# A change to a kernel

A Trainium2 kernel in raw Bass. Each change is traced through the code before it is run; then its result is given, and at the end why.

## The inputs

From the reference program:

~~~python
kernel_name = 'mk_flamingo_gated_d4_seqx_r8_f4e1b5'
~~~

The reference program's inputs, by name, type and shape:

~~~text
x: float32 [128, 64, 128]
ctx_1024: float32 [128, 64, 128]
mask_1x1xSxS2_ik0: int32 [1, 1, 64, 64]
mask_BxS2_bf0: bool [128, 64]
g_xattn: float32 [4]
g_ffn: float32 [4]
L0_ffn_in_proj_w: float32 [384, 128]
L0_ffn_in_proj_b: float32 [384]
L0_ffn_out_proj_w: float32 [128, 128]
L0_ffn_out_proj_b: float32 [128]
L0_ffn_ln1_g: float32 [128]
L0_ffn_ln1_b: float32 [128]
L0_ffn_ln2_g: float32 [128]
L0_ffn_ln2_b: float32 [128]
L0_ffn_wg: float32 [128, 8]
L0_ffn_w1: float32 [8, 128, 512]
L0_ffn_b1: float32 [8, 512]
L0_ffn_w2: float32 [8, 512, 128]
L0_ffn_b2: float32 [8, 128]
L1_xattn_w_sim: float32 [384]
L1_xattn_b_sim: float32 [1]
L1_xattn_W_qv: float32 [512, 128]
L1_xattn_b_qv: float32 [128]
L1_ffn_Wg: float32 [16, 128]
L1_ffn_W1: float32 [16, 128, 128]
L1_ffn_b1: float32 [16, 128]
L1_ffn_W2: float32 [16, 128, 128]
L1_ffn_b2: float32 [16, 128]
L1_ffn_W3: float32 [16, 128, 128]
L1_ffn_b3: float32 [16, 128]
L2_xattn_w_q: float32 [128, 128]
L2_xattn_b_q: float32 [128]
L2_xattn_w_k: float32 [128, 128]
L2_xattn_b_k: float32 [128]
L2_xattn_w_v: float32 [128, 128]
L2_xattn_b_v: float32 [128]
L2_xattn_w_o: float32 [128, 128]
L2_xattn_b_o: float32 [128]
L2_ffn_gamma: float32 [128]
L2_ffn_beta: float32 [128]
L2_ffn_router_w: float32 [8, 128]
L2_ffn_W1: float32 [8, 128, 512]
L2_ffn_W2: float32 [8, 512, 128]
L3_xattn_Wq: float32 [128, 128]
L3_xattn_bq: float32 [128]
L3_xattn_Wk: float32 [128, 128]
L3_xattn_bk: float32 [128]
L3_xattn_Wv: float32 [128, 128]
L3_xattn_bv: float32 [128]
L3_xattn_Wo: float32 [128, 128]
L3_xattn_bo: float32 [128]
L3_xattn_ln1_g: float32 [128]
L3_xattn_ln1_b: float32 [128]
L3_xattn_W1: float32 [128, 512]
L3_xattn_b1: float32 [512]
L3_xattn_W2: float32 [512, 128]
L3_xattn_b2: float32 [128]
L3_xattn_ln2_g: float32 [128]
L3_xattn_ln2_b: float32 [128]
L3_ffn_Wq: float32 [128, 128]
L3_ffn_routers: float32 [255, 128]
L3_ffn_leaf_keys: float32 [256, 128]
L3_ffn_leaf_values: float32 [256, 128]
L3_ffn_Wout_w: float32 [128, 128]
L3_ffn_Wout_b: float32 [128]
~~~

## The kernel

This version passes the check below. Parts that the changes do not touch are left out, as marked.

~~~python
from contextlib import ExitStack
import numpy as np
import concourse.bass as bass
from concourse import mybir
F32 = mybir.dt.float32
F32R = mybir.dt.float32r
U8 = mybir.dt.uint8
I32 = mybir.dt.int32
BF16 = mybir.dt.bfloat16
ALU = mybir.AluOpType
ACT = mybir.ActivationFunctionType
AX = mybir.AxisListType
P = 128
B, S, D = 128, 64, 128
TOKENS = B * S
TILES = TOKENS // P
G = 4
GROUPS = TILES // G
N = G * P
BG = N // S
# ... lines 21 to 27 left out
HEADS, HD = 16, 8
L2_E, L2_H, L2_TEMP = 8, 512, 1.5
FFN = 512
LEAVES = 256
BIG = 3.4028234e38
DROP = -1e30
def reuse(eng, sem, value):
    if not (isinstance(value, int) and value <= 0):
        eng.wait_ge(sem, value)
# ... lines 37 to 70 left out
class Chip:
    def __init__(self, nc, ctx, dram):
        self.nc, self.dram = nc, dram
        self.x_all = ctx.enter_context(nc.sbuf_tensor("x_all", [P, TILES, D], F32))
        self.ident = ctx.enter_context(nc.sbuf_tensor("ident", [P, P], F32))
        self.tanh_g = ctx.enter_context(nc.sbuf_tensor("tanh_g", [P, 8], F32))
        self.neg_half = ctx.enter_context(nc.sbuf_tensor("neg_half", [P, G], F32))
        self.passed = {e: ctx.enter_context(nc.semaphore(f"passed_{e}")) for e in ("v", "pool", "act", "pe")}
        self.scores = ctx.enter_context(nc.psum_tensor("scores", [P, 2, 1024], F32))
        self.bank = [self.scores[:, k // 2, k % 2 * 512:(k % 2 + 1) * 512] for k in range(4)]
        self.bank += [ctx.enter_context(nc.psum_tensor(f"bank{k}", [P, 512], F32)) for k in range(4, 8)]
class Phase:
    def __init__(self, chip, name):
        self.chip, self.nc, self.name = chip, chip.nc, name
# ... lines 85 to 92 left out
    def sem(self, what):
        self.sems.append(self.nc.alloc_semaphore(f"{self.name}_{what}"))
        return self.sems[-1]
    def sb(self, what, shape, dt=F32):
        return self.ctx.enter_context(self.nc.sbuf_tensor(f"{self.name}_{what}", shape, dt))
# ... lines 98 to 110 left out
        self.chip = ph.chip
# ... lines 112 to 125 left out
    def pool_rstd(self, pool, i):
        wait_apart(pool, self.var_done, i * G + G, self.chip.passed["pool"])
        pool.tensor_scalar(self.var_eps[:, :], self.mv[:, :, 1], LN_EPS, None, ALU.add).then_inc(self.eps_added, 1)
        pool.wait_ge(self.eps_added, i + 1)
        pool.tensor_tensor(self.rstd[:, :], self.var_eps[:, :], self.chip.neg_half[:, :], ALU.pow)\
            .then_inc(self.rstd_done, 1)
# ... lines 132 to 146 left out
def transposes(pe, bank, tiles, ident):
    for t, src in enumerate(tiles):
        done = pe.transpose(bank[:, t * P:(t + 1) * P], src, ident[:, :])
    return done
# ... lines 151 to 170 left out
    nc, dram, x_all, bank = chip.nc, chip.dram, chip.x_all, chip.bank
# ... lines 172 to 186 left out
        tanh_g = chip.tanh_g[:, 0:1]
# ... lines 188 to 237 left out
def l0_attention(chip, y1_all, logits, ahead):
    nc, dram, x_all, bank, ident = chip.nc, chip.dram, chip.x_all, chip.bank, chip.ident
    H, HD0 = L0_HEADS, L0_HD
    scale = HD0 ** -0.5
    with Phase(chip, "l0att") as ph:
        ln0, ln1 = LayerNorm(ph, "ln0"), LayerNorm(ph, "ln1")
        wqkv, wo = ph.sb("wqkv", [P, 3 * D]), ph.sb("wo", [P, D])
        b_cols, bq_scaled, k_bias = ph.sb("b_cols", [P, 3]), ph.sb("bq_scaled", [P, 1]), ph.sb("k_bias", [P, H])
        of_head, bv, bo = ph.sb("of_head", [P, H]), ph.sb("bv", [P, D]), ph.sb("bo", [P, D])
        ln_g, ln_b, wg = ph.sb("ln_g", [P, D]), ph.sb("ln_b", [P, D]), ph.sb("wg", [P, L0_E])
        z, z_t = ph.sb("z", [P, 2, G, D]), ph.sb("z_t", [P, 2, N])
        q_t, k_heads, val = ph.sb("q_t", [P, 2, N]), ph.sb("k_heads", [P, 2, G, H, P]), ph.sb("val", [P, 2, G, D])
        neg_top, sums, share = ph.sb("neg_top", [P, G, H]), ph.sb("sums", [P, G, H]), ph.sb("share", [P, G, H])
        probs, probs_t = ph.sb("probs", [P, G, H, P]), ph.sb("probs_t", [P, 2, H, P])
        o_t, residual = ph.sb("o_t", [P, 2, N]), ph.sb("residual", [P, 2, G, D])
# ... lines 253 to 257 left out
        z_done, z_turned, z_t_done = ph.sem("z"), ph.sem("z_turned"), ph.sem("z_t")
        k_made, q_made, v_made = ph.sem("k_made"), ph.sem("q_made"), ph.sem("v_made")
        k_out, q_out, v_out = ph.sem("k_out"), ph.sem("q_out"), ph.sem("v_out")
        scored, topped, exped = ph.sem("scored"), ph.sem("topped"), ph.sem("exped")
        share_done, shared, p_turned, p_t_done = ph.sem("share"), ph.sem("shared"), ph.sem("p_turned"), ph.sem("p_t")
        o_made, o_t_done, proj_done = ph.sem("o_made"), ph.sem("o_t"), ph.sem("proj")
# ... lines 264 to 269 left out
        row = lambda ap: ap[:, :].unsqueeze(1).to_broadcast([P, G, D])
# ... lines 271 to 280 left out
        with nc.Block() as block:
# ... lines 282 to 293 left out
            def _(pool):
# ... lines 295 to 308 left out
                def shift(i, h):
                    pool.wait_ge(gained, i + 1)
                    reuse(pool, y1_turned, i - 1)
                    reuse(pool, y1_kept, i - 1)
                    pool.tensor_tensor(y1[:, h], normed[:, :, :], row(ln_b), ALU.add).then_inc(y1_done, 1)
# ... lines 314 to 328 left out
            def _(pe):
                pe.wait_ge(w_in, 9 * DMA)
                def turn_z(i, h):
                    pe.wait_ge(z_done, i * G + G)
                    reuse(pe, k_out, i * H)
                    transposes(pe, bank[6], [z[:, h, t, :] for t in range(G)], ident).then_inc(z_turned, 1)
# ... lines 335 to 339 left out
                def make_v(i, h):
# ... lines 341 to 345 left out
                def scores(i, h, t):
                    if t == 0:
                        pe.wait_ge(q_out, i + 1)
                        pe.wait_ge(k_out, (i + 1) * H)
                    reuse(pe, exped, (i * G + t - 1) * H)
                    pe.matmul(bank[t % 2][:, :], q_t[:, h, t * P:(t + 1) * P],
                              k_heads[:, h, t].rearrange("p n m -> p (n m)"), start=True, stop=True).then_inc(scored, 1)
                def turn(i, t):
# ... lines 354 to 356 left out
                def values(i, h, t):
                    pe.wait_ge(p_t_done, i * G + t + 1)
                    if t == 0:
                        pe.wait_ge(v_out, i + 1)
                        reuse(pe, o_t_done, i)
                    for n in range(H):
                        mm = pe.matmul(bank[4][n * HD0:(n + 1) * HD0, t * P:(t + 1) * P],
                                       val[:, h, t, n * HD0:(n + 1) * HD0], probs_t[:, t % 2, n, :],
                                       start=True, stop=True)
                    mm.then_inc(o_made, 1)
                def project(i, h):
                    pe.wait_ge(o_t_done, i + 1)
                    reuse(pe, res_done, i)
                    for t in range(G):
                        mm = pe.matmul(bank[5][:, t * D:(t + 1) * D], o_t[:, h, t * P:(t + 1) * P], wo[:, :],
                                       start=True, stop=True)
                    mm.then_inc(proj_done, 1)
# ... lines 374 to 400 left out
            def _(act):
                act.wait_ge(w_in, 9 * DMA)
                act.wait_ge(consts_done, 2)
                def z_out(i, h):
                    act.wait_ge(z_turned, i + 1)
                    act.activation(z_t[:, h], bank[6][:, :], ACT.Identity).then_inc(z_t_done, 1)
# ... lines 407 to 410 left out
                def k_parts(i, h):
# ... lines 412 to 416 left out
                def exp(i, t):
                    act.wait_ge(topped, i * G + t + 1)
                    reuse(act, p_turned, (i - 1) * G + t + 1)
                    for n in range(H):
                        act.activation(probs[:, t, n, :], bank[t % 2][:, n * P:(n + 1) * P], ACT.Exp,
                                       bias=neg_top[:, t, n:n + 1], accum_out=sums[:, t, n:n + 1]).then_inc(exped, 1)
# ... lines 423 to 427 left out
                def o_out(i, h):
# ... lines 429 to 455 left out
            def _(v):
# ... lines 457 to 465 left out
                def value_rows(i, h):
                    v.wait_ge(v_made, i + 1)
                    reuse(v, o_made, (i - 1) * G)
                    v.tensor_tensor(val[:, h], bank[7][:, :].rearrange("p (t d) -> p t d", t=G), row(bv), ALU.add)\
                        .then_inc(v_out, 1)
# ... lines 471 to 517 left out
def l0_route(chip, logits, weight, ahead, w12, b12):
    nc, dram, bank = chip.nc, chip.dram, chip.bank
    E, C = L0_E, L0_FF // P
    with Phase(chip, "l0route") as ph:
# ... lines 522 to 527 left out
        shifted, exps = ph.sb("shifted", [P, TILES, E]), ph.sb("exps", [P, TILES, E])
# ... lines 529 to 607 left out
def l0_experts(chip, y1_all, weight, w12, b12):
    nc, dram, x_all, bank, ident = chip.nc, chip.dram, chip.x_all, chip.bank, chip.ident
    E = L0_E
    with Phase(chip, "l0moe") as ph:
# ... lines 612 to 623 left out
        tanh_g = chip.tanh_g[:, 4:5]
        row = lambda ap: ap[:, :].unsqueeze(1).to_broadcast([P, G, D])
# ... lines 626 to 744 left out
def l1_mix(chip, ahead):
    nc, dram, x_all, bank, ident = chip.nc, chip.dram, chip.x_all, chip.bank, chip.ident
    with Phase(chip, "l1mix") as ph:
# ... lines 748 to 765 left out
        scored, topped, shifted, exped = ph.sem("scored"), ph.sem("topped"), ph.sem("shifted"), ph.sem("exped")
# ... lines 767 to 779 left out
        tanh_g = chip.tanh_g[:, 1:2]
        tiles = lambda ap: ap.rearrange("p (t d) -> p t d", t=G)
        with nc.Block() as block:
# ... lines 783 to 911 left out
            def _(v):
                v.wait_ge(w_in, 5 * DMA)
                v.wait_ge(zeroed, 1)
                scores = bank[1][:, 0:G * S].rearrange("p (t s) -> p t s", t=G)
# ... lines 916 to 1002 left out
def l1_ffn(chip, ahead):
    nc, dram, x_all, bank, ident = chip.nc, chip.dram, chip.x_all, chip.bank, chip.ident
    E, EG, PER = L1_E, L1_GROUPS, L1_E // L1_GROUPS
    with Phase(chip, "l1ffn") as ph:
# ... lines 1007 to 1009 left out
        earlier = ph.sb("earlier", [P, EG, EG])
# ... lines 1011 to 1021 left out
        K = 4
        act1, act3, hid = ph.sb("act1", [P, K, N]), ph.sb("act3", [P, K, N]), ph.sb("hid", [P, K, N])
        bias, acc = ph.sb("bias", [P, G, D]), ph.sb("acc", [P, G, D])
        w_in, ones_set = ph.sem("w_in"), ph.sem("ones_set")
        z_done, z_turned, z_t_done = ph.sem("z"), ph.sem("z_turned"), ph.sem("z_t")
# ... lines 1027 to 1034 left out
        tanh_g = chip.tanh_g[:, 5:6]
        PARTS = (5 + 2 * G, 6 + 2 * G, 7)
        STEPS = sum(PARTS)
        with nc.Block() as block:
# ... lines 1039 to 1074 left out
            def _(pe):
                pe.wait_ge(w_in, 5 * DMA)
                ahead.wait(pe)
                def turn(i, h):
# ... lines 1079 to 1140 left out
            def _(act):
# ... lines 1142 to 1146 left out
                def z_out(i, h):
                    act.wait_ge(z_turned, i + 1)
                    reuse(act, gated, i)
                    act.activation(z_t[:, :], bank[0][:, :], ACT.Identity).then_inc(z_t_done, 1)
                    act.activation(z_high[:, h], bank[0][:, :], ACT.Identity).then_inc(z_high_done, 1)
# ... lines 1152 to 1155 left out
                def weights_out(i, h):
                    act.wait_ge(w_turned, i + 1)
                    act.activation(w_t[:, h], bank[0][0:E, :], ACT.Identity).then_inc(w_t_done, 1)
# ... lines 1159 to 1185 left out
            def _(v):
# ... lines 1187 to 1281 left out
                def add_output(i, h, e):
# ... lines 1283 to 1304 left out
class Gathered:
    def __init__(self, ph, chip, picks):
        self.chip, self.picks = chip, picks
        self.rows = ph.sb("gathered", [P, 2, G, picks.K, D])
        self.landed, self.joined = [ph.sem("gathered0"), ph.sem("gathered1")], ph.sem("joined")
    def pool_gather(self, pool, i, parts):
        K = self.picks.K
# ... lines 1312 to 1319 left out
    def vector(self, v, i):
        K, x = self.picks.K, self.chip.x_all
        v.wait_ge(self.landed[i % 2], (i // 2 + 1) * K * G * DMA)
        for k in range(K):
            for t in range(G):
                n = i * G + t
                if k:
                    v.wait_ge(self.joined, i * K * G + (k - 1) * G + t + 1)
                v.scalar_tensor_tensor(out=x[:, n, :], in0=self.rows[:, i % 2, t, k, :],
                                       scalar=self.picks.share[:, k, n:n + 1], in1=x[:, n, :],
                                       op0=ALU.mult, op1=ALU.add).then_inc(self.joined, 1)
        v.wait_ge(self.joined, (i + 1) * K * G)
class AsItIs:
    def __init__(self, ph, chip):
        pass
    def pool_gather(self, pool, i, parts):
        pass
    def vector(self, v, i):
# ... lines 1338 to 1359 stand in the diff
        q_out, k_out, v_out = ph.sem("q_out"), ph.sem("k_out"), ph.sem("v_out")
        scored, topped, shifted, exped = ph.sem("scored"), ph.sem("topped"), ph.sem("shifted"), ph.sem("exped")
        p_turned, p_t_done, pv_done = ph.sem("p_turned"), ph.sem("p_t"), ph.sem("pv")
        rsum_done, o_done = ph.sem("rsum"), ph.sem("o")
# ... lines 1364 to 1376 stand in the diff
                do(i, *more)
        def tile(n, do):
            if 0 <= n < TILES:
                do(n)
        with nc.Block() as block:
            @block.sync
            def _(sp):
# ... lines 1384 to 1386 left out
                sp.dma_start(of_head[:, :], dram["of_head"]).then_inc(w_in, DMA)
# ... lines 1388 to 1395 left out
            def _(pool):
                pool.memset(v_blocks[:, :, :, :, :], 0.0).then_inc(blocks_set, 1)
                pool.wait_ge(blocks_set, 1)
                for j2 in range(2):
                    pool.memset(v_blocks[half_rows(j2), :, :, :, 2 * HD + j2], 1.0).then_inc(blocks_set, 1)
                pool.wait_ge(blocks_set, 3)
                parts = G * joined.picks.K if joins is not AsItIs else 0
                def gather(i, which):
                    joined.pool_gather(pool, i, range(which * parts // G, (which + 1) * parts // G))
                def slot(n, i, s):
# ... lines 1406 to 1452 stand in the diff
                                           ctx_t[:, i % 2, tb * S:(tb + 1) * S],
# ... lines 1454 to 1474 stand in the diff
                    for half in range(2):
# ... lines 1476 to 1520 stand in the diff
                    act.activation(z_t[:, :], bank[7][:, :], ACT.Identity).then_inc(z_t_done, 1)
                def k_parts(i, which):
                    if which.start == 0:
                        act.wait_ge(k_made, i + 1)
                        reuse(act, scored, (i - 1) * G)
                    for j in which:
                        act.activation(k_heads[:, i % 2, :, j, :], bank[7][:, :].rearrange("p (t k) -> p t k", k=S),
                                       ACT.Identity, bias=k_bias[:, j:j + 1], scale=of_head[:, j:j + 1])\
                            .then_inc(k_out, 1)
                def q_parts(i):
                    act.wait_ge(q_made, i + 1)
                    reuse(act, scored, (i - 1) * G)
                    act.activation(q_t[:, i % 2], bank[7][:, :], ACT.Identity, bias=q_bias[:, 0:1], scale=scale)\
                        .then_inc(q_out, 1)
                def exp(n):
# ... lines 1536 to 1564 stand in the diff
                v.wait_ge(w_in, 9 * DMA)
# ... lines 1566 to 1573 stand in the diff
                def apply(i):
# ... lines 1575 to 1589 stand in the diff
                    v.wait_ge(scored, n + 1)
                    v.tensor_reduce(peak, raw, AX.X, ALU.max).then_inc(topped, 1)
                    reuse(v, p_turned, (n - R + 1) * 2)
                    v.wait_ge(topped, n + 1)
                    v.tensor_tensor(probs[:, n % R], raw, peak.unsqueeze(2).to_broadcast([P, HEADS, S]), ALU.subtract)\
                        .then_inc(shifted, 1)
# ... lines 1596 to 1602 stand in the diff
                    v.tensor_tensor(o[:, 2 * pair:2 * pair + 2, :].rearrange("p t (a j d) -> p (t a) j d", a=HP, j=2),
                                    pv[:, :, 0:2 * HD].rearrange("p a (j d) -> p a j d", j=2),
                                    rsum[:, pair].unsqueeze(3).to_broadcast([P, 2 * HP, 2, HD]), ALU.mult)\
                        .then_inc(o_done, 1)
# ... lines 1607 to 1634 stand in the diff
        self.mask, self.flags = ph.sb("mask", [S, S], I32), ph.sb("flags", [S, S])
        self.drop, self.twice = ph.sb("drop", [P, S], BF16), ph.sb("twice", [P, 2, S], BF16)
        self.mask_in, self.steps = ph.sem("mask_in"), ph.sem("mask_steps")
    def load(self, sp):
        sp.dma_start(self.mask[:, :], self.chip.dram["l2_mask"]).then_inc(self.mask_in, DMA)
    def vector_setup(self, v):
        v.wait_ge(self.mask_in, DMA)
        v.memset(self.drop[:, :], 0.0).then_inc(self.steps, 1)
        v.memset(self.twice[:, :, :], 0.0).then_inc(self.steps, 1)
        v.tensor_copy(self.flags[:, :], self.mask[:, :]).then_inc(self.steps, 1)
        v.wait_ge(self.steps, 3)
        for b in range(2):
            v.tensor_copy(self.twice[0:S, b, :], self.chip.ident[0:S, 0:S]).then_inc(self.steps, 1)
        v.tensor_scalar(self.drop[0:S, :], self.flags[:, :], 0.0, DROP, ALU.is_equal, ALU.mult).then_inc(self.steps, 1)
    def ready(self, pe):
# ... lines 1650 to 1656 stand in the diff
    def __init__(self, ph, chip):
        self.chip = chip
        self.mask, self.flags = ph.sb("mask", [P, TILES * S], U8), ph.sb("flags", [P, TILES])
        self.mask_rows, self.drop = ph.sb("mask_rows", [2, TILES * S], U8), ph.sb("drop", [P, TILES, S], BF16)
        self.half_f, self.half = ph.sb("half_f", [2, P]), ph.sb("half", [P, P], BF16)
        self.dead = ph.sb("dead", [P, TILES])
        self.mask_in, self.steps, self.nan_steps = ph.sem("mask_in"), ph.sem("mask_steps"), ph.sem("nan_steps")
    def load(self, sp):
        sp.dma_start(self.mask_rows[:, :], self.chip.dram["l3_mask_rows"]).then_inc(self.mask_in, DMA)
        sp.dma_start(self.half_f[:, :], self.chip.dram["tile_half"]).then_inc(self.mask_in, DMA)
        sp.dma_start(self.mask[:, :], self.chip.dram["l3_mask"]).then_inc(self.mask_in, DMA)
    def vector_setup(self, v):
        v.wait_ge(self.mask_in, 3 * DMA)
        v.memset(self.half[:, :], 0.0).then_inc(self.steps, 1)
        v.memset(self.drop[:, :, :], 0.0).then_inc(self.steps, 1)
        v.wait_ge(self.steps, 2)
        v.tensor_copy(self.half[0:2, :], self.half_f[:, :]).then_inc(self.steps, 1)
        v.tensor_scalar(self.drop[0:2, :, :].rearrange("b t k -> b (t k)"), self.mask_rows[:, :], 1.0, DROP,
                        ALU.min, ALU.mult).then_inc(self.steps, 1)
        v.tensor_reduce(self.flags[:, :], self.mask[:, :].rearrange("p (t k) -> p t k", k=S), AX.X, ALU.min)\
            .then_inc(self.nan_steps, 1)
        v.wait_ge(self.nan_steps, 1)
        v.tensor_scalar(self.flags[:, :], self.flags[:, :], BIG, BIG, ALU.mult, ALU.mult).then_inc(self.nan_steps, 1)
        v.wait_ge(self.nan_steps, 2)
        v.tensor_tensor(self.dead[:, :], self.flags[:, :], self.flags[:, :], ALU.subtract).then_inc(self.nan_steps, 1)
        v.wait_ge(self.nan_steps, 3)
# ... lines 1683 to 1689 stand in the diff
    def __init__(self, ph, chip, bias):
        self.chip, self.bias, self.x_done = chip, bias, ph.sem("x")
    def load(self, sp):
        pass
# ... lines 1694 to 1699 left out
    def pool_rstd(self, pool, i):
        pass
    def pool(self, pool, i):
        pass
    def out_free(self, v, uses):
        reuse(v, self.x_done, uses)
    def vector_output(self, v, i, out, projected, proj_out):
        v.tensor_tensor(out, projected, self.bias[:, :].unsqueeze(1).to_broadcast([P, G, D]), ALU.add)\
            .then_inc(proj_out, 1)
        v.wait_ge(proj_out, i + 1)
    def vector(self, v, i, out, tanh_g):
        x = self.chip.x_all
        v.scalar_tensor_tensor(out=group_of(x, i), in0=out, scalar=tanh_g, in1=group_of(x, i),
                               op0=ALU.mult, op1=ALU.add).then_inc(self.x_done, 1)
class Picks:
    def __init__(self, chip, ctx, name, picks, experts, tiles):
        nc, sb = chip.nc, lambda what, shape, dt=F32: ctx.enter_context(nc.sbuf_tensor(f"{name}_{what}", shape, dt))
# ... lines 1717 to 1723 left out
def l2_ffn(chip, ahead, picks):
    nc, dram, x_all, bank, ident = chip.nc, chip.dram, chip.x_all, chip.bank, chip.ident
    E, C, K, NT, STRIDE = L2_E, L2_H // P, picks.K, picks.NT, picks.stride
    T = 4 * G
# ... lines 1728 to 1730 left out
    with Phase(chip, "l2ffn") as ph:
# ... lines 1732 to 1740 left out
        best, place, shifted = ph.sb("best", [P, T]), ph.sb("place", [P, T, E]), ph.sb("shifted", [P, T, E])
# ... lines 1742 to 1746 left out
        past, tile_e, before = ph.sb("past", [P, NT, E]), ph.sb("tile_e", [P, NT]), ph.sb("before", [P, NT])
# ... lines 1748 to 1754 left out
        z_turned, z_t_done, gated = ph.sem("z_turned"), ph.sem("z_t"), ph.sem("gated")
# ... lines 1756 to 1762 left out
        tanh_g = chip.tanh_g[:, 6:7]
# ... lines 1764 to 1768 left out
        with nc.Block() as block:
            @block.sync
            def _(sp):
# ... lines 1772 to 1785 left out
                sp.wait_ge(scattered, K * TILES * DMA)
# ... lines 1787 to 1833 left out
            def _(pe):
                pe.wait_ge(w_in, CONSTS * DMA)
                pe.wait_ge(filled, 5)
                def turn_z(i):
                    pe.wait_ge(z_done, i * G + G)
                    reuse(pe, z_t_done, i)
                    transposes(pe, bank[0], [z[:, i * G + t, :] for t in range(G)], ident).then_inc(z_turned, 1)
                def router(i):
                    pe.wait_ge(z_t_done, i + 1)
# ... lines 1843 to 1866 left out
                def turn(q):
# ... lines 1868 to 2116 left out
class NormToY:
    def __init__(self, ph, chip, out_bias, y_all):
        self.chip, self.out_bias, self.y_all = chip, out_bias, y_all
        self.ln = LayerNorm(ph, "ln1")
        self.gain, self.bias = ph.sb("ln1_g", [P, D]), ph.sb("ln1_b", [P, D])
# ... lines 2122 to 2136 left out
    def pool_rstd(self, pool, i):
        self.ln.pool_rstd(pool, i)
    def pool(self, pool, i):
        pool.wait_ge(self.normed_done, i * G + G)
        pool.tensor_tensor(self.normed[:, :, :], self.normed[:, :, :], self.row(self.gain), ALU.mult)\
            .then_inc(self.gained, 1)
        pool.wait_ge(self.gained, i + 1)
        pool.tensor_tensor(group_of(self.y_all, i), self.normed[:, :, :], self.row(self.bias), ALU.add)\
            .then_inc(self.y_done, 1)
    def out_free(self, v, uses):
        reuse(v, self.normed_done, uses * G)
    def vector_output(self, v, i, out, projected, proj_out):
        v.wait_ge(self.res_done, i + 1)
        v.tensor_tensor(out, projected, self.residual[:, :, :], ALU.add).then_inc(proj_out, 1)
        wait_apart(v, proj_out, i + 1, self.chip.passed["v"])
        self.ln.vector_stats(v, i, lambda t: out[:, t, :])
    def vector(self, v, i, out, tanh_g):
        reuse(v, self.y_done, i)
        self.ln.vector_apply(v, i, lambda t: out[:, t, :], self.normed, self.normed_done)
def l3_mlp(chip, y_all):
    nc, dram, x_all, bank, ident = chip.nc, chip.dram, chip.x_all, chip.bank, chip.ident
    C = FFN // P
    with Phase(chip, "l3mlp") as ph:
# ... lines 2160 to 2171 left out
        tanh_g = chip.tanh_g[:, 3:4]
        row = lambda ap: ap[:, :].unsqueeze(1).to_broadcast([P, G, D])
# ... lines 2174 to 2282 left out
def l3_tree(chip):
    nc, dram, x_all, bank, ident = chip.nc, chip.dram, chip.x_all, chip.bank, chip.ident
    NODES, C = LEAVES - 1, LEAVES // P
    with Phase(chip, "l3tree") as ph:
        ln = LayerNorm(ph, "ln")
        wq, rt, vt, wo = ph.sb("wq", [P, D]), ph.sb("rt", [P, NODES]), ph.sb("vt", [P, LEAVES]), ph.sb("wo", [P, D])
        wr, vo, bo = ph.sb("wr", [P, LEAVES]), ph.sb("vo", [P, C, D]), ph.sb("bo", [P, D])
# ... lines 2290 to 2293 left out
        z_done, z_turned, z_t_done = ph.sem("z"), ph.sem("z_turned"), ph.sem("z_t")
# ... lines 2295 to 2299 left out
        tanh_g = chip.tanh_g[:, 7:8]
        DEPTH = LEAVES.bit_length() - 1
        STEPS = 2 * DEPTH
        with nc.Block() as block:
            @block.sync
            def _(sp):
# ... lines 2306 to 2311 left out
                for h in range(2):
                    sp.wait_ge(stored[h], loads(GROUPS - 2 + h, h))
# ... lines 2314 to 2320 left out
            def _(pe):
# ... lines 2322 to 2328 left out
                def turn_z(i, h):
                    pe.wait_ge(z_done, i * G + G)
                    reuse(pe, z_t_done, i)
                    transposes(pe, bank[0], [z[:, h, t, :] for t in range(G)], ident).then_inc(z_turned, 1)
                def node_scores(i, h):
                    pe.wait_ge(z_t_done, i + 1)
# ... lines 2335 to 2365 left out
            def _(act):
                def z_out(i, h):
                    act.wait_ge(z_turned, i + 1)
                    reuse(act, gated, (i - 1) * 2)
                    act.activation(z_t[:, h], bank[0][:, :], ACT.Identity).then_inc(z_t_done, 1)
# ... lines 2371 to 2377 left out
                def leaves_out(i):
                    reuse(act, summed, i)
                    for c in range(C):
                        act.wait_ge(lp_turned, i * C + c + 1)
                        act.activation(lp_t[:, c], bank[3 + c][:, :], ACT.Identity).then_inc(lp_t_done, 1)
# ... lines 2383 to 2391 left out
            def _(v):
# ... lines 2393 to 2418 left out
                def output(i, h):
                    v.wait_ge(summed, i + 1)
                    reuse(v, x_done, i)
                    v.tensor_tensor(out[:, :, :], bank[5][:, :].rearrange("p (t d) -> p t d", t=G),
                                    bo[:, :].unsqueeze(1).to_broadcast([P, G, D]), ALU.add).then_inc(biased, 1)
# ... lines 2424 to 2438 left out
def build(nc, dram):
    with ExitStack() as ctx:
        chip = Chip(nc, ctx, dram)
# ... lines 2442 to 2462 left out
        with nc.sbuf_tensor("y_all", [P, TILES, D], F32) as y_all:
            cross_attention(chip, "l3", 3, PaddingMask, lambda ph, c, bias: NormToY(ph, c, bias, y_all),
                            lambda ph, c: Gathered(ph, c, picks))
            l3_mlp(chip, y_all)
        l3_tree(chip)
# ... lines 2468 to 2474 stand in the diff
    out = {
        "x": i["x"].reshape(TOKENS, D),
        "ctx": i["ctx_1024"].reshape(TOKENS, D),
        "ctx_t": i["ctx_1024"].reshape(TOKENS, D).T,
        "g_xattn": rows(i["g_xattn"]),
        "g_ffn": rows(i["g_ffn"]),
        "ident": np.eye(P, dtype=np.float32),
# ... lines 2482 to 2501 left out
        "l1_wqv": i["L1_xattn_W_qv"].reshape(4, D, D).transpose(1, 0, 2),
        "l1_bqv": rows(i["L1_xattn_b_qv"]),
        "l1_wg": i["L1_ffn_Wg"].T,
        "l1_w1": i["L1_ffn_W1"].transpose(2, 0, 1),
        "l1_w3": i["L1_ffn_W3"].transpose(2, 0, 1),
        "l1_w2": i["L1_ffn_W2"].transpose(2, 0, 1),
        "l1_b1": i["L1_ffn_b1"].T,
# ... lines 2509 to 2515 stand in the diff
        "l2_wk": i["L2_xattn_w_k"].T,
        "l2_wv": i["L2_xattn_w_v"].T,
# ... lines 2518 to 2524 stand in the diff
        "l2_beta": cols(i["L2_ffn_beta"]),
        "l2_seg": np.broadcast_to((np.arange(4 * G + 1) > 0).astype(np.float32), (P, L2_E, 4 * G + 1)),
        "l2_base": rows(np.arange(L2_E, dtype=np.float32) * (TOKENS + P)),
        "l2_steps": rows(np.arange(TILES, dtype=np.float32) * P),
        "l2_numbers": rows(np.arange(136, dtype=np.float32)),
        "l2_w1": i["L2_ffn_W1"].transpose(1, 0, 2),
        "l2_w2": i["L2_ffn_W2"].reshape(L2_E, L2_H // P, P, D).transpose(2, 0, 1, 3),
        "l3_mask_rows": i["mask_BxS2_bf0"].reshape(TILES, 2, S).transpose(1, 0, 2).reshape(2, -1),
        "l3_mask": np.repeat(i["mask_BxS2_bf0"].reshape(TILES, 2, S).transpose(1, 0, 2), S, axis=0).reshape(P, -1),
        "l3_wq": i["L3_xattn_Wq"],
        "l3_wk": i["L3_xattn_Wk"],
        "l3_wv": i["L3_xattn_Wv"],
# ... lines 2537 to 2543 stand in the diff
        "l3_w1": i["L3_xattn_W1"],
        "l3_b1": cols(i["L3_xattn_b1"]),
        "l3_w2": i["L3_xattn_W2"].reshape(FFN // P, P, D).transpose(1, 0, 2),
        "l3_b2": rows(i["L3_xattn_b2"]),
        "l3_ln2_g": rows(i["L3_xattn_ln2_g"]),
# ... lines 2549 to 2557 left out
def kernel(**inputs):
# ... lines 2559 to 2562 left out
    dram = {k[3:]: nc.dram_tensor(k, a.shape, mybir.dt.from_np(a.dtype), kind="ExternalInput").ap()
            for k, a in arrays.items()}
    for name, shape in (("x1", (TOKENS, D)), ("y1_t", (P, TOKENS)), ("x2", (TOKENS, D))):
        dram[name] = nc.dram_tensor(f"scratch_{name}", shape, F32, kind="Internal").ap()
    dram["out"] = nc.dram_tensor("out", (TOKENS, D), F32, kind="ExternalOutput").ap()
# ... lines 2568 to 2570 left out
~~~

## The check

Each version is built for the chip and then run in the instruction-level simulator with its race detector on. The run must end, and the outputs must be finite and agree with the reference within bounds. A version can fail by a data race, a semaphore race, a deadlock, NaN or inf, wrong values, a read of memory that it has not written, or a refusal by the build. The simulator fills memory that was never written with NaN and refuses most reads of bytes that still belong to an earlier tile. The race detector takes semaphore waits and drains, with what follows from them, as order. Queue order serves between TensorE's matmuls and transposes, except in the row-tile case below; on another engine it does not order a compute instruction's write after an earlier compute instruction's read, whatever the distance. It also counts as data races, when nothing orders them, two engines on one PSUM bank and 32-partition quadrant, reads included; two matmuls from different row tiles of one tiling mode into one bank and quadrant; and two Pool instructions in which different Q7 cores both read or both write the same 16 partitions, the cores being counted from each operand's start partition. A wait on an engine's compute instruction covers its earlier compute instructions. Most reads of SBUF or PSUM bytes last written under another tensor's name are refused, padding included.

## Change 1, to the kernel above

~~~diff
--- before.py
+++ after.py
@@ -1338,22 +1338,24 @@
         pass
 def cross_attention(chip, name, gate, mask_of, after, joins, ahead=None):
     nc, dram, x_all, bank, ident = chip.nc, chip.dram, chip.x_all, chip.bank, chip.ident
-    F, J, HP, R = 2, HEADS // 2, HEADS // 2, 3
+    Q, J, HP, R, RT = 4, HEADS // 4, HEADS // 2, 3, 4
     scale = HD ** -0.5
     W = 2 * HD + 2
     with Phase(chip, name) as ph:
         ln = LayerNorm(ph, "ln")
         wq, wk, wv, wo = (ph.sb(n, [P, D]) for n in ("wq", "wk", "wv", "wo"))
-        bk, bq, bv, bo = ph.sb("bk", [P, 1]), ph.sb("bq", [P, 1]), ph.sb("bv", [P, D // 2]), ph.sb("bo", [P, D])
+        bk, bq, bv, bo = ph.sb("bk", [P, 1]), ph.sb("bq", [P, 1]), ph.sb("bv", [P, 1]), ph.sb("bo", [P, D])
+        bv_wide, bias = ph.sb("bv_wide", [P, P]), ph.sb("bias", [P, D])
         of_head, k_bias, q_bias = ph.sb("of_head", [P, J]), ph.sb("k_bias", [P, J]), ph.sb("q_bias", [P, 1])
         ctx_t = ph.sb("ctx_t", [P, 2, N])
         z, z_t, q_t = ph.sb("z", [P, R, G, D]), ph.sb("z_t", [P, N]), ph.sb("q_t", [P, 2, N])
         k_heads, v_blocks = ph.sb("k_heads", [P, 2, BG, J, S]), ph.sb("v_blocks", [P, 2, BG, HP, W])
         probs, top = ph.sb("probs", [P, R, HEADS, S]), ph.sb("top", [P, 2, HEADS])
-        probs_t = ph.sb("probs_t", [P, 2, HP, P])
+        probs_t = ph.sb("probs_t", [P, RT, HP, P])
         rsum, o, o_t = ph.sb("rsum", [P, 2, 2 * HP, 2]), ph.sb("o", [P, G, D]), ph.sb("o_t", [P, N])
         out = ph.sb("out", [P, 2, G, D])
         w_in, blocks_set, qk_consts = ph.sem("w_in"), ph.sem("blocks_set"), ph.sem("qk_consts")
+        bv_spread, bv_made, bias_done = ph.sem("bv_spread"), ph.sem("bv_made"), ph.sem("bias")
         ctx_in = [ph.sem("ctx_in0"), ph.sem("ctx_in1")]
         z_done, z_turned, z_t_done = ph.sem("z"), ph.sem("z_turned"), ph.sem("z_t")
         q_made, k_made, v_made = ph.sem("q_made"), ph.sem("k_made"), ph.sem("v_made")
@@ -1364,13 +1366,13 @@
         o_turned, o_t_done, projected = ph.sem("o_turned"), ph.sem("o_t"), ph.sem("projected")
         proj_out = ph.sem("proj_out")
         mask = mask_of(ph, chip)
-        tail = after(ph, chip, bo)
+        tail = after(ph, chip, bias)
         joined = joins(ph, chip)
         ctx_t_dram = dram["ctx_t"].rearrange("p (g n) -> p g n", g=GROUPS)
         tanh_g = chip.tanh_g[:, gate:gate + 1]
         half_rows = lambda b: slice(b * S, (b + 1) * S)
         def over_tiles(slot):
-            for n in range(TILES + G):
+            for n in range(TILES + 2 * G):
                 slot(n, n // G, n % G)
         def group(i, do, *more):
             if 0 <= i < GROUPS:
@@ -1406,47 +1408,37 @@
                     group(i + 3, gather, s)
                     if s == 0:
                         group(i - 2, lambda g: tail.pool_rstd(pool, g))
-                        group(i - 2, lambda g: tail.pool(pool, g))
                     if s == 1:
                         group(i + 2, lambda g: ln.pool_rstd(pool, g))
                         group(i - 1, lambda g: tail.pool_residual(pool, g, z[:, g % R], proj_out))
+                    if s == 2:
+                        group(i - 2, lambda g: tail.pool(pool, g))
+                pool.wait_ge(bias_done, 1)
                 for i in range(3):
                     for which in range(G):
                         gather(i, which)
                     if i < 2:
                         ln.pool_rstd(pool, i)
                 over_tiles(slot)
-                for i in range(GROUPS - 1, GROUPS):
-                    tail.pool_rstd(pool, i)
-                    tail.pool(pool, i)
             @block.tensor
             def _(pe):
                 pe.wait_ge(w_in, 9 * DMA)
                 mask.ready(pe)
+                pe.wait_ge(bv_spread, 1)
+                pe.matmul(bank[6][:, 0:D], bv_wide[:, :], wo[:, :], start=True, stop=True).then_inc(bv_made, 1)
                 def turn_z(i):
                     pe.wait_ge(z_done, i * G + G)
-                    reuse(pe, v_out, i * 2)
+                    reuse(pe, v_out, (i - 1) * 2)
                     transposes(pe, bank[7], [z[:, i % R, t, :] for t in range(G)], ident).then_inc(z_turned, 1)
                 def make_k(i):
                     pe.wait_ge(ctx_in[i % 2], (i // 2 + 1) * DMA)
-                    pe.wait_ge(z_t_done, i + 1)
+                    pe.wait_ge(z_t_done, min(i + 1, GROUPS))
                     pe.matmul(bank[7][:, :], wk[:, :], ctx_t[:, i % 2], start=True, stop=True).then_inc(k_made, 1)
                 def make_q(i):
                     pe.wait_ge(k_out, (i + 1) * J)
                     pe.matmul(bank[7][:, :], wq[:, :], z_t[:, :], start=True, stop=True).then_inc(q_made, 1)
-                def turn_o(i):
-                    pe.wait_ge(o_done, i * 2 + 2)
-                    pe.wait_ge(q_out, min(i + 3, GROUPS))
-                    transposes(pe, bank[7], [o[:, t, :] for t in range(G)], ident).then_inc(o_turned, 1)
-                def project(i):
-                    pe.wait_ge(o_t_done, i + 1)
-                    for t in range(G):
-                        mm = pe.matmul(bank[7][:, t * D:(t + 1) * D], o_t[:, t * P:(t + 1) * P], wo[:, :],
-                                       start=True, stop=True)
-                    mm.then_inc(projected, 1)
                 def make_v(i):
                     pe.wait_ge(q_out, i + 1)
-                    reuse(pe, proj_out, i - 1)
                     for tb in range(BG):
                         for j2 in range(2):
                             mm = pe.matmul(bank[7][half_rows(j2), tb * S:(tb + 1) * S],
@@ -1454,21 +1446,39 @@
                                            wv[:, :].rearrange("p (a j d) -> p j a d", j=2, d=HD)[:, j2],
                                            start=True, stop=True)
                     mm.then_inc(v_made, 1)
+                def turn_o(i):
+                    pe.wait_ge(o_done, i * 2 + 2)
+                    transposes(pe, bank[6], [o[:, t, :] for t in range(G)], ident).then_inc(o_turned, 1)
+                def project(i):
+                    pe.wait_ge(o_t_done, i + 1)
+                    pe.wait_ge(o_done, min(i * 2 + 3, GROUPS * 2))
+                    for t in range(G):
+                        mm = pe.matmul(bank[6][:, t * D:(t + 1) * D], o_t[:, t * P:(t + 1) * P], wo[:, :],
+                                       start=True, stop=True)
+                    mm.then_inc(projected, 1)
+                def rows_of(n, w):
+                    return [(g, bank[n % 2 * 2 + g % 2], slice(w * J * S, (w + 1) * J * S)) for g in (2 * w, 2 * w + 1)]
                 def scores(n):
-                    i, t = n // G, n % G
-                    if t == 0:
-                        pe.wait_ge(q_out, i + 1)
-                        pe.wait_ge(k_out, (i + 1) * J)
-                    reuse(pe, shifted, n - 1)
-                    for f in range(F):
-                        mask.bias(pe, n, bank[n % 2 * F + f][:, :])
+                    parts = []
+                    if n >= 0:
+                        parts += [(n, part) for part in rows_of(n, 1)]
+                    if n + 1 < TILES:
+                        if (n + 1) % G == 0:
+                            pe.wait_ge(q_out, (n + 1) // G + 1)
+                            pe.wait_ge(k_out, ((n + 1) // G + 1) * J)
+                        reuse(pe, shifted, n)
+                        parts += [(n + 1, part) for part in rows_of(n + 1, 0)]
+                    for m, (g, out, cols) in parts:
+                        mask.bias(pe, m, out[:, cols])
                     for b in range(2):
-                        for f in range(F):
-                            mm = pe.matmul(bank[n % 2 * F + f][half_rows(b), :],
-                                           q_t[half_rows(f), i % 2, t * P + b * S:t * P + (b + 1) * S],
-                                           k_heads[half_rows(f), i % 2, t * 2 + b].rearrange("p j k -> p (j k)"),
+                        for m, (g, out, cols) in parts:
+                            i, t = m // G, m % G
+                            r = slice(g * 32, (g + 1) * 32)
+                            mm = pe.matmul(out[half_rows(b), cols], q_t[r, i % 2, t * P + b * S:t * P + (b + 1) * S],
+                                           k_heads[r, i % 2, t * 2 + b].rearrange("p j k -> p (j k)"),
                                            start=False, stop=True)
-                    mm.then_inc(scored, 1)
+                    if n >= 0:
+                        mm.then_inc(scored, 1)
                 def turn(n):
                     pe.wait_ge(exped, n + 1)
                     row = probs[:, n % R].rearrange("p j k -> p (j k)")
@@ -1476,45 +1486,57 @@
                         reuse(pe, p_t_done, (n - 1) * 2 + half + 1)
                         transposes(pe, bank[4 + half], [row[:, a * P:(a + 1) * P] for a in range(half * 4, half * 4 + 4)],
                                    ident).then_inc(p_turned, 1)
-                def values(n):
-                    i, t = n // G, n % G
-                    pe.wait_ge(p_t_done, n * 2 + 2)
-                    if t == 0:
+                def values(pair):
+                    i = pair // 2
+                    reuse(pe, o_done, pair)
+                    if pair % 2:
+                        reuse(pe, proj_out, i)
+                    else:
+                        reuse(pe, o_t_done, i)
                         pe.wait_ge(v_out, i * 2 + 2)
-                    if t % 2 == 0:
-                        reuse(pe, o_done, n // 2)
-                    for hp in range(HP):
-                        c = (t % 2 * HP + hp) * W
-                        for b in range(2):
-                            mm = pe.matmul(bank[6][half_rows(b), c:c + W], probs_t[:, n % 2, hp, half_rows(b)],
-                                           v_blocks[:, i % 2, t * 2 + b, hp, :], start=True, stop=True)
+                    for n in (pair * 2, pair * 2 + 1):
+                        t = n % G
+                        pe.wait_ge(p_t_done, n * 2 + 2)
+                        for a in range(HP):
+                            u, w, jp = a // 4, a // 2 % 2, a % 2
+                            hp = 2 * (2 * w + u) + jp
+                            c = (n % 2 * HP + hp) * W
+                            for b in range(2):
+                                mm = pe.matmul(bank[6][half_rows(b), c:c + W], probs_t[:, n % RT, a, half_rows(b)],
+                                               v_blocks[:, i % 2, t * 2 + b, hp, :], start=True, stop=True)
                     mm.then_inc(pv_done, 1)
                 def slot(n, i, s):
-                    tile(n + 1, scores)
-                    if s == 0:
-                        group(i + 1, turn_z)
-                    if s == 2:
-                        group(i - 1, turn_o)
-                    if s == 3:
-                        group(i + 1, make_v)
-                    tile(n, turn)
+                    if n + 1 < TILES:
+                        scores(n + 1)
                     if s == 0:
                         group(i + 1, make_k)
+                        tile(n, turn)
+                        group(i - 1, lambda g: values(g * 2 + 1))
                     if s == 1:
                         group(i + 1, make_q)
+                        tile(n, turn)
+                        group(i - 1, turn_o)
                     if s == 2:
+                        group(i + 1, make_v)
+                        tile(n, turn)
+                        group(i, lambda g: values(g * 2))
+                    if s == 3:
+                        group(i + 2, turn_z)
+                        tile(n, turn)
                         group(i - 1, project)
-                    tile(n - 1, values)
                 turn_z(0)
                 make_k(0)
                 make_q(0)
+                scores(-1)
                 make_v(0)
+                turn_z(1)
                 scores(0)
                 over_tiles(slot)
             @block.scalar
             def _(act):
                 act.wait_ge(w_in, 9 * DMA)
                 act.wait_ge(qk_consts, 2)
+                act.wait_ge(blocks_set, 3)
                 def z_out(i):
                     act.wait_ge(z_turned, i + 1)
                     reuse(act, q_made, i)
@@ -1536,29 +1558,42 @@
                     act.wait_ge(shifted, n + 1)
                     mask.exp(act, n, probs[:, n % R].rearrange("p j k -> p (j k)")).then_inc(exped, 1)
                 def turned(n):
-                    reuse(act, pv_done, n - 1)
+                    reuse(act, pv_done, n // 2 - 1)
                     for half in range(2):
                         act.wait_ge(p_turned, n * 2 + half + 1)
-                        act.activation(probs_t[:, n % 2, half * 4:half * 4 + 4].rearrange("p a q -> p (a q)"),
+                        act.activation(probs_t[:, n % RT, half * 4:half * 4 + 4].rearrange("p a q -> p (a q)"),
                                        bank[4 + half][:, :], ACT.Identity).then_inc(p_t_done, 1)
+                def value_rows(i):
+                    act.wait_ge(v_made, i + 1)
+                    reuse(act, pv_done, (i - 1) * 2)
+                    for j2 in range(2):
+                        r = half_rows(j2)
+                        act.activation(v_blocks[r, i % 2, :, :, j2 * HD:(j2 + 1) * HD],
+                                       bank[7][r, :].rearrange("p (t a d) -> p t a d", t=BG, a=HP), ACT.Identity)\
+                            .then_inc(v_out, 1)
                 def o_out(i):
                     act.wait_ge(o_turned, i + 1)
-                    act.activation(o_t[:, :], bank[7][:, :], ACT.Identity).then_inc(o_t_done, 1)
+                    act.activation(o_t[:, :], bank[6][:, :], ACT.Identity).then_inc(o_t_done, 1)
                 def slot(n, i, s):
                     tile(n, exp)
                     if s == 0:
-                        group(i + 1, z_out)
+                        group(i + 1, k_parts, range(0, 2))
                     if s == 1:
-                        group(i + 1, k_parts, range(4, 8))
-                    if s == 2:
                         group(i + 1, q_parts)
-                        group(i - 1, o_out)
+                    if s == 3:
+                        group(i + 2, z_out)
                     tile(n, turned)
                     if s == 0:
-                        group(i + 1, k_parts, range(0, 4))
+                        group(i + 1, k_parts, range(2, 4))
+                    if s == 1:
+                        group(i - 1, o_out)
+                    if s == 2:
+                        group(i + 1, value_rows)
                 z_out(0)
                 k_parts(0, range(0, J))
                 q_parts(0)
+                value_rows(0)
+                z_out(1)
                 over_tiles(slot)
             @block.vector
             def _(v):
@@ -1566,8 +1601,14 @@
                 v.wait_ge(blocks_set, 3)
                 v.tensor_scalar(q_bias[:, :], bq[:, :], scale, None, ALU.mult).then_inc(qk_consts, 1)
                 v.tensor_scalar(k_bias[:, :], of_head[:, :], bk[:, 0:1], None, ALU.mult).then_inc(qk_consts, 1)
+                v.memset(bv_wide[:, :], 1.0).then_inc(qk_consts, 1)
+                v.wait_ge(qk_consts, 3)
+                v.tensor_scalar(bv_wide[:, :], bv_wide[:, :], bv[:, 0:1], None, ALU.mult).then_inc(bv_spread, 1)
                 mask.vector_setup(v)
                 tail.vector_setup(v)
+                v.wait_ge(bv_made, 1)
+                v.tensor_tensor(bias[:, :], bank[6][:, 0:D], bo[:, :], ALU.add).then_inc(bias_done, 1)
+                v.wait_ge(bias_done, 1)
                 def stats(i):
                     joined.vector(v, i)
                     ln.vector_stats(v, i, lambda t: x_all[:, i * G + t, :])
@@ -1575,15 +1616,6 @@
                     reuse(v, z_turned, i - R + 1)
                     tail.z_free(v, i - R + 1)
                     ln.vector_apply(v, i, lambda t: x_all[:, i * G + t, :], z[:, i % R], z_done)
-                def value_rows(i):
-                    v.wait_ge(v_made, i + 1)
-                    reuse(v, pv_done, (i - 1) * G)
-                    for j2 in range(2):
-                        r = half_rows(j2)
-                        v.tensor_tensor(v_blocks[r, i % 2, :, :, j2 * HD:(j2 + 1) * HD],
-                                        bank[7][r, :].rearrange("p (t a d) -> p t a d", t=BG, a=HP),
-                                        bv[r, :].rearrange("p (a d) -> p a d", a=HP).unsqueeze(1)
-                                        .to_broadcast([S, BG, HP, HD]), ALU.add).then_inc(v_out, 1)
                 def shift(n):
                     raw = chip.scores[:, n % 2].rearrange("p (j k) -> p j k", k=S)
                     peak = top[:, n % 2]
@@ -1596,7 +1628,7 @@
                 def normalize(i, pair):
                     pv = bank[6][:, 0:2 * HP * W].rearrange("p (a w) -> p a w", w=W)
                     n = i * 2 + pair + 1
-                    v.wait_ge(pv_done, n * 2)
+                    v.wait_ge(pv_done, n)
                     v.reciprocal(rsum[:, pair], pv[:, :, 2 * HD:W]).then_inc(rsum_done, 1)
                     v.wait_ge(rsum_done, n)
                     reuse(v, o_turned, i)
@@ -1607,28 +1639,25 @@
                 def add_output(i):
                     v.wait_ge(projected, i + 1)
                     tail.out_free(v, i - 1)
-                    tail.vector_output(v, i, out[:, i % 2], bank[7][:, :].rearrange("p (t d) -> p t d", t=G), proj_out)
+                    tail.vector_output(v, i, out[:, i % 2], bank[6][:, :].rearrange("p (t d) -> p t d", t=G), proj_out)
                 def slot(n, i, s):
-                    tile(n + 1, shift)
                     if s == 0:
+                        group(i - 2, add_output)
+                    if s == 1:
                         group(i - 1, normalize, 1)
-                        group(i - 2, lambda g: tail.vector(v, g, out[:, g % 2], tanh_g))
-                    if s == 1:
                         group(i + 2, stats)
                     if s == 2:
+                        group(i - 2, lambda g: tail.vector(v, g, out[:, g % 2], tanh_g))
                         group(i + 2, apply)
+                    if s == 3:
                         group(i, normalize, 0)
-                    if s == 3:
-                        group(i - 1, add_output)
-                        group(i + 1, value_rows)
+                    tile(n + 1, shift)
                 stats(0)
                 apply(0)
-                value_rows(0)
-                shift(0)
                 stats(1)
                 apply(1)
+                shift(0)
                 over_tiles(slot)
-                tail.vector(v, GROUPS - 1, out[:, (GROUPS - 1) % 2], tanh_g)
 class QueryKeyMask:
     def __init__(self, ph, chip):
         self.chip = chip
@@ -1650,7 +1679,7 @@
         pe.wait_ge(self.steps, 6)
     def bias(self, pe, n, scores):
         pe.matmul(scores, self.twice[:, :, :].rearrange("k b q -> k (b q)"),
-                  self.drop[:, :].unsqueeze(1).to_broadcast([P, 8, S]), start=True, stop=False)
+                  self.drop[:, :].unsqueeze(1).to_broadcast([P, 4, S]), start=True, stop=False)
     def exp(self, act, n, row):
         return act.activation(row, row, ACT.Exp)
 class PaddingMask:
@@ -1683,7 +1712,7 @@
     def ready(self, pe):
         pe.wait_ge(self.steps, 4)
     def bias(self, pe, n, scores):
-        pe.matmul(scores, self.half[:, :], self.drop[:, n].unsqueeze(1).to_broadcast([P, 8, S]), start=True, stop=False)
+        pe.matmul(scores, self.half[:, :], self.drop[:, n].unsqueeze(1).to_broadcast([P, 4, S]), start=True, stop=False)
     def exp(self, act, n, row):
         return act.activation(row, row, ACT.Exp, bias=self.dead[:, n:n + 1])
 class AddToX:
@@ -2468,7 +2497,6 @@
 def layouts(i):
     rows = lambda a: np.broadcast_to(np.asarray(a).reshape(1, -1), (P, np.asarray(a).size))
     cols = lambda a: np.asarray(a).reshape(-1, P).T
-    by_parity = lambda a: np.repeat(np.asarray(a).reshape(HEADS // 2, 2, HD).transpose(1, 0, 2).reshape(2, -1), S, axis=0)
     s = np.arange(P)
     age = s[None, :] - s[:, None]
     same = (s[None, :] // S) == (s[:, None] // S)
@@ -2509,7 +2537,7 @@
         "l1_b3": i["L1_ffn_b3"].T,
         "l1_b2": i["L1_ffn_b2"],
         "earlier4": np.broadcast_to(np.tri(L1_GROUPS, k=-1, dtype=np.float32), (P, L1_GROUPS, L1_GROUPS)),
-        "of_head": (s[:, None] % S // HD == np.arange(HEADS // 2)[None, :]).astype(np.float32),
+        "of_head": (s[:, None] % 32 // HD == np.arange(4)[None, :]).astype(np.float32),
         "tile_half": (np.arange(2)[:, None] == s[None, :] // S).astype(np.float32),
         "l2_mask": i["mask_1x1xSxS2_ik0"][0, 0],
         "l2_wq": i["L2_xattn_w_q"].T,
@@ -2518,7 +2546,7 @@
         "l2_wo": i["L2_xattn_w_o"].T,
         "l2_bq": cols(i["L2_xattn_b_q"]),
         "l2_bk": cols(i["L2_xattn_b_k"]),
-        "l2_bv": by_parity(i["L2_xattn_b_v"]),
+        "l2_bv": cols(i["L2_xattn_b_v"]),
         "l2_bo": rows(i["L2_xattn_b_o"]),
         "l2_wr": i["L2_ffn_router_w"].T,
         "l2_gamma": cols(i["L2_ffn_gamma"]),
@@ -2537,7 +2565,7 @@
         "l3_wo": i["L3_xattn_Wo"],
         "l3_bq": cols(i["L3_xattn_bq"]),
         "l3_bk": cols(i["L3_xattn_bk"]),
-        "l3_bv": by_parity(i["L3_xattn_bv"]),
+        "l3_bv": cols(i["L3_xattn_bv"]),
         "l3_bo": rows(i["L3_xattn_bo"]),
         "l3_ln1_g": rows(i["L3_xattn_ln1_g"]),
         "l3_ln1_b": rows(i["L3_xattn_ln1_b"]),
~~~

### Trace

1. Hunks in order.
 - Constants: F=2 becomes Q, J=4, RT=4. `bv` is [P,1]; `bv_wide` and `bias` are new; `probs_t` has 4 slots; three semaphores are added.
 - The tail gets `bias`; `over_tiles` runs to TILES+2G.
 - Pool: tail calls move by slot, and a `bias_done` wait is added.
 - PE: bias matmul into bank 6; the `turn_z` wait becomes `(i - 1) * 2`; `turn_o`/`project` move to bank 6; `scores` uses four 32-row groups; `values` works by pair; the slot order is new.
 - Act: waits `blocks_set`; takes over `value_rows`; slot order is new.
 - Vector: builds `bv_wide` and `bias`; loses `value_rows`; slots are reordered.
 - Masks: broadcast 4 instead of 8. Layouts: `of_head` by 32, `bv` by `cols`.

2. Sizes. P=128, S=64, TILES=64, GROUPS=16, BG=8. `k_heads` per partition goes from 2*8*8*64*4 = 32768 bytes to 16384, and `probs_t` from 8192 to 16384. `bv_wide` and `bias` add 512 bytes each, and `bv` shrinks. The net is a decrease, so space closes.

3. Bias fold. `bv_wide[k,m] = bv[k]`, then `pe.matmul(bank[6][:, 0:D], bv_wide, wo)` gives sum_k bv[k]*wo[k,n] on every row. The probabilities are divided by their own sum, so bv passes through unchanged and `bias = bv@wo + bo` is right. Ordering: memset raises `qk_consts` to 3, Vector waits 3, and the product raises `bv_spread` before `mask.vector_setup`. PE waits `mask.ready` and then `bv_spread`; Vector waits `bv_made` only after both setups. No cycle. The activation wait on `qk_consts` 2 is met by the second in-order Vector increment. Pool waits `bias_done`. This closes.

4. Head order. Row group g holds heads 4g..4g+3, and `of_head` uses p%32//8 with j in 0..3. Group g lands in bank `n%2*2 + g%2`, columns w*256, with g = 2w+u. Transposed block a therefore has u=a//4, w=a//2%2, jp=a%2 and head pair 2g+jp, which equals `hp = 2 * (2 * w + u) + jp`. For a=2: u=0, w=1, hp=4, which is heads 8 and 9 of group 2. The values are right.

5. Does the second mask bias of a bank destroy the first half? `start=True` clears written bits across the 2 KiB bank, not data, per the Trainium skill's PSUM page. Half w=0 finishes both b parts in `scores(n-1)` before half w=1 is biased in `scores(n)`, and nothing accumulates on w=0 afterwards. The data survives.

6. Row tiles. One call of `scores(n)` uses groups 2,3 for tile n and 0,1 for tile n+1, so four different banks. Across calls, group 0 (call n-1) and group 2 (call n) share a bank. For middle n, `reuse(pe, shifted, n)` implies `scored` >= n, whose increment sits on the last matmul of `scores(n-1)`. For n=0 that wait is absent, and for n=63 the branch is skipped. Full-row bias matmuls and transposes stand between the two there. Whether these serve as order is not certain, so this is left as a possible fault only.

7. Bank 7 on PE, prologue: `turn_z(0)`, `make_k(0)`, `make_q(0)`, `scores(-1)`, `make_v(0)`, `turn_z(1)`. Each writer needs the previous result evacuated.
 - `make_k(0)`: waits `z_t_done` 1. Good.
 - `make_q(0)`: waits `k_out` 4. Good.
 - `make_v(0)`: waits `q_out` 1. Good.
 - `turn_z(1)`: waits `z_done` 8, then `reuse(pe, v_out, (i - 1) * 2)`, which is value 0, and `reuse` emits no wait for value <= 0.

8. Who reads the `make_v(0)` result? Activation, in `value_rows(0)`: `act.wait_ge(v_made, i + 1)`, then two activations reading `bank[7][r, :]`, each raising `v_out`, to 2. `turn_z(1)` transposes into `bank[7]` columns 0:512 on all partitions. Could `z_done` 8 carry the order? It comes from Vector's `apply(1)`. Vector no longer runs `value_rows`, and its prologue up to `apply(1)` waits on nothing that follows the Activation reads. The deferred `shift(0)` comes after `apply(1)`. So no path runs from those reads to the PE write.

9. Middle trip, i=5. Slot n=22 (s=2): `make_v(6)`, `turn(22)`, `values(10)`. The latter waits `v_out` 12, which is `value_rows(5)`. Slot n=23: `scores(24)` waits `shifted` 24 and has no `q_out` wait, since 25%4 is not 0; then `turn_z(7)` waits `v_out` (7-1)*2 = 12. `value_rows(6)` raises `v_out` to 13 and 14, so 14 is needed. Does another semaphore cover it? `value_rows(6)` is Activation's last work in slot 22, after `turned(22)`. `shifted` 24 comes from Vector's `shift(23)`, which needs `scored` 24 and, through `p_turned` (23-3+1)*2 = 42, PE transposes only. `turn(22)` needs `p_t_done` from `turned(21)`. None of these follows `value_rows(6)`. `turn(23)`, which would wait `exped` 24 and so cover Activation's slot 22, is issued after `turn_z(7)`.

10. Last trip: `turn_z(15)` at n=55 waits 28, while `value_rows(14)` ends at 30. The same gap exists in every group. The former count `i * 2` was the one that matched `value_rows(i-1)`. The write and read share all four quadrants of bank 7 on two engines. The PSUM page says hardware does not arbitrate this.

11. Bank 6. `values(2i)` at s=2 waits `o_done` 2i and `o_t_done` i. `project(i-1)` waits `o_done` min(2i+1, 32), after `normalize(i,0)`. `values(2i+1)` waits `proj_out` i. `turn_o(i)` waits `o_done` 2i+2. Each change of user is covered.

12. `probs_t` with 4 slots: `turned(n)` waits `pv_done` n//2-1. For n=4 that is 1, so pair 0 (tiles 0,1) is consumed and slot 0 is free. For n=7, 2 frees slot 3. `normalize` waits `pv_done` n, one increment per pair. `v_blocks[i%2]` is rewritten after `pv_done` (i-1)*2, covering group i-2. These close.

13. Deadlock. `values(31)`, `turn_o(15)` and `project(15)` fall in group 16, `add_output(15)` and the tail in group 17, and Pool's rstd and tail also in group 17. `add_output(i-2)` in group i needs `project(i-2)` from group i-1. No cycle appears in the printed waits.

14. Weighing: the missing order between `value_rows(i-1)` reading bank 7 and `turn_z(i)` writing it is present from the first group on every schedule, since no semaphore path exists. It ranks above the row-tile question of step 6, which is the same class. No space, shape or cycle fault precedes it. The forecast is a data race on PSUM bank 7, first met at `turn_z(1)`.

Verdict before the run: it fails with a data race (chance of passing: 3 in 100).

### Result

The version failed with a data race.

~~~text
PsumBankConflict: PSUM bank conflict (core 0): PE WRITE(scores) and the earlier PE WRITE(scores) both use PSUM bank 0, partitions 0-31, and nothing orders them: the earlier instruction is PE instruction #5083 and engine PE is only synchronized with PE instructions through #5080. PSUM collision: two Tensor Engine matmuls from different row tiles (stationary operands at SBUF partitions 0 and 64, tiling mode 32x64) write the same PSUM bank quadrant (partitions 0-63 and 0-63) without ordering. The PE array runs different row tiles of one tiling mode concurrently; on trn2 this is NRT error 1004 (PSUM_COLLISION) at 4 or more fp32 columns per matmul and silently wrong sums at 1-2 columns.
Prior Instruction I-10224 :  PE Matmult out=[dt.float32@scores_set:[[2048, 64], [1, 256]]] in=[dt.float32@l2_k_heads_set:[[4096, 32], [1, 256]], dt.float32@l2_q_t_set:[[1024, 32], [1, 64]]] start_tensor_calc=False stop_tensor_calc=True tile_size=(32, 64) tile_position=(0, 0) 
Current Instruction I-10254 :  PE Matmult out=[dt.float32@scores_set+256:[[2048, 64], [1, 256]]] in=[dt.float32@l2_k_heads_set+262144:[[4096, 32], [1, 256]], dt.float32@l2_q_t_set+65536:[[1024, 32], [1, 64]]] start_tensor_calc=False stop_tensor_calc=True tile_size=(32, 64) tile_position=(64, 0) 
~~~

## Trying a fix

Step 6 left this open: PE #5083, group 0 at partition 0, precedes group 2 at 64 in bank 0; `scores(-1)` to `scores(0)` has no wait, nor has `scores(63)`. An unconditional `shifted` wait orders the end; restoring `v_out` `i * 2` orders the start through `make_v(0)` and mends steps 7-10.

~~~diff
--- before.py
+++ after.py
@@ -1429,5 +1429,5 @@
                 def turn_z(i):
                     pe.wait_ge(z_done, i * G + G)
-                    reuse(pe, v_out, (i - 1) * 2)
+                    reuse(pe, v_out, i * 2)
                     transposes(pe, bank[7], [z[:, i % R, t, :] for t in range(G)], ident).then_inc(z_turned, 1)
                 def make_k(i):
@@ -1460,4 +1460,5 @@
                     return [(g, bank[n % 2 * 2 + g % 2], slice(w * J * S, (w + 1) * J * S)) for g in (2 * w, 2 * w + 1)]
                 def scores(n):
+                    reuse(pe, shifted, n)
                     parts = []
                     if n >= 0:
@@ -1467,5 +1468,4 @@
                             pe.wait_ge(q_out, (n + 1) // G + 1)
                             pe.wait_ge(k_out, ((n + 1) // G + 1) * J)
-                        reuse(pe, shifted, n)
                         parts += [(n + 1, part) for part in rows_of(n + 1, 0)]
                     for m, (g, out, cols) in parts:
~~~

`turn_z(1)` now waits for both reads of `value_rows(0)`, which follow `v_made` and so every matmul of `scores(-1)`. `scores(63)` waits `shifted` 63, hence `scored` 63. Later `value_rows(i - 1)` stands one Activation slot before the work of `turn_z(i)` and needs only earlier pairs, so no cycle appears. No space is added. What remains is a hidden fault in left-out tail code or in the two-half PSUM accumulation, which looks less likely than a pass. Chance of passing: 82 in 100.

The patched version passed the check.

The run confirms that the two edits together clear the reported pair, and nothing hidden behind it failed; it was not run on a chip. By the printed code the `v_out` edit alone orders the reported pair, since at n=0 `reuse(pe, shifted, n)` still emits no wait. Neither edit was tested alone, so the bank 7 race and `scores(63)` are not proven separately. The patch cures the fault. `scores(63)` now also waits for `shift(62)`, where `scored` 63 would do. "needs only earlier pairs" is false: `value_rows` also waits `v_made`.

## Why change 1 failed

The rule that queue order does not serve across row tiles is in the stated check and the message. Before the change, `bank[n % 2 * F + f]` gave each bank one row tile, `half_rows(f)`, so queue order served. `rows_of` now puts two row tiles of one tile into one bank, in successive calls.

The Trainium skill's PSUM page also records such collisions on trn2. The skill's TensorE page says matmuls complete in program order, and full-row work stands between this pair, so harm from this pair is unclear.

The trace in hindsight. The class came out right through another pair first. Step 6 had the reported place, n=0, and also n=63, but left it as "a possible fault only"; the result settles that the full-row bias matmuls and transposes between the n=0 pair are no order for the checker.

Step 14 is false as a forecast of the report: "It ranks above the row-tile question" and "data race on PSUM bank 7, first met at `turn_z(1)`". The report is bank 0, at `scores(0)`.

Steps 7 to 10 hold: `turn_z(1)` waits for nothing on `v_out` where 2 is needed, and `turn_z(7)` waits 12 where 14 is needed. The patched version has `reuse(pe, v_out, i * 2)`, so it lacks this second fault, which the message does not report.

To carry over. When matmuls from different row tiles of one tiling mode write the same PSUM bank and quadrant in successive calls, find the semaphore wait or drain, direct or through other engines, that orders each two calls, especially the prologue call with no increment and the last call whose branch skips the wait.
